# A change to a kernel

A Trainium2 kernel in raw Bass. Each change is traced through the code before it is run; then its result is given, and at the end why.

## The inputs

From the reference program:

~~~python
kernel_name = 'mk_seq_postln_d1_jaxref_r4_98ecc4'
~~~

The reference program's inputs, by name, type and shape:

~~~text
L0_attn_hidden: float32 [8, 512, 512]
L0_attn_time_decay: float32 [512]
L0_attn_time_first: float32 [512]
L0_attn_time_mix_key: float32 [1, 1, 512]
L0_attn_time_mix_value: float32 [1, 1, 512]
L0_attn_time_mix_receptance: float32 [1, 1, 512]
L0_attn_Wk: float32 [512, 512]
L0_attn_Wv: float32 [512, 512]
L0_attn_Wr: float32 [512, 512]
L0_attn_Wo: float32 [512, 512]
L0_ffn_router_w: float32 [8, 512]
L0_ffn_down_w: float32 [8, 16, 512]
L0_ffn_up_w: float32 [8, 512, 16]
~~~

## The kernel

This version passes the check below.

~~~python
from contextlib import ExitStack
import concourse.bass as bass
from concourse import mybir
F32 = mybir.dt.float32
F32R = mybir.dt.float32r
ALU = mybir.AluOpType
ACT = mybir.ActivationFunctionType
AX = mybir.AxisListType
NB, T, H = 8, 512, 512
C = H // 128
NT = T // 128
E, I = 8, 16
EI = E * I
HD = EI + E
U = NB * C
NEG = -1e38
EPS = 1e-5
NKT = 3
NRW = 7
TABLES = "natural_log_exp_and_others"
def rwkv_moe_postln(nc, x, xt, vec, wk, wv, wr, wo, dr, up, tri, out):
    with ExitStack() as ctx:
        def sb(name, shape, dt=F32):
            return ctx.enter_context(nc.sbuf_tensor(name, shape, dt))
        def bank(name, n=1):
            return ctx.enter_context(nc.psum_tensor(name, [128, 512 * n], F32))
        def sem(name):
            return ctx.enter_context(nc.semaphore(name))
        WKH, WKL = sb("WKH", [128, C, H], F32R), sb("WKL", [128, C, H], F32R)
        WVH, WVL = sb("WVH", [128, C, H], F32R), sb("WVL", [128, C, H], F32R)
        WRH, WRL = sb("WRH", [128, C, H], F32R), sb("WRL", [128, C, H], F32R)
        WO = sb("WO", [128, C, H])
        DR = sb("DR", [128, C, HD])
        UP = sb("UP", [128, H])
        IDN = sb("IDN", [128, 128])
        TRI = sb("TRI", [128, E * E])
        VEC = sb("VEC", [128, 5, C])
        CST = sb("CST", [128, 6, C])
        XT = sb("XT", [128, C, T + 1])
        XN = [sb(f"XN{i}", [128, NT, H]) for i in range(2)]
        D = sb("D", [128, C, T])
        KT = [sb(f"KT{i}", [128, T]) for i in range(NKT)]
        KH, KL = sb("KH", [128, C, T], F32R), sb("KL", [128, C, T], F32R)
        VH, VL = sb("VH", [128, C, T], F32R), sb("VL", [128, C, T], F32R)
        RH, RL = sb("RH", [128, C, T], F32R), sb("RL", [128, C, T], F32R)
        M = sb("M", [128, T + 1])
        EX = [sb(f"EX{i}", [128, 4, T]) for i in range(2)]
        NUM, DEN = sb("NUM", [128, T + 1]), sb("DEN", [128, T + 1])
        TT = [sb(f"TT{i}", [128, T]) for i in range(2)]
        NN = [sb(f"NN{i}", [128, T]) for i in range(2)]
        RW = [sb(f"RW{i}", [128, T]) for i in range(NRW)]
        X1T = sb("X1T", [128, C, T])
        S1, S2 = X1T[:, 0, :], X1T[:, 1, :]
        GT, EQ = X1T[:, 2, 0:256], X1T[:, 2, 256:512]
        HS = sb("HS", [128, NT, HD])
        AGT = sb("AGT", [128, T])
        GS = sb("GS", [128, 3, NT * E])
        GM = sb("GM", [128, 3, NT])
        ST, MV = sb("ST", [128, NT, 6]), sb("MV", [128, NT, 2])
        SUM, SQ, MU2 = sb("SUM", [128, NT]), sb("SQ", [128, NT]), sb("MU2", [128, NT])
        LV1, RS1, NM1 = sb("LV1", [128, NT]), sb("RS1", [128, NT]), sb("NM1", [128, NT])
        LV2, RS2, NM2 = sb("LV2", [128, NT]), sb("RS2", [128, NT]), sb("NM2", [128, NT])
        PK, PR = bank("PK"), bank("PR")
        PV = [bank("PV0"), bank("PV1")]
        PY = bank("PY", 2)
        PX = [bank("PX0"), bank("PX1")]
        TD, TF, NTD, CC, NCC = (CST[:, i, :] for i in range(5))
        ONE, EPC = CST[:, 5, 0:1], CST[:, 5, 1:2]
        def sems(names):
            return {n: sem("s_" + n) for n in names.split()}
        q = sems("vec ws0 ws1 ws2 wo dr up tri out0 out1 out2 out3 xt0 xt1 xt2 xt3 xn0 xn1 xn2 xn3 xm0 xm1 xm2 xm3 "
                 "cst cm idn etd td cc hw lw z0 z1 "
                 "d kt hi lo k v r m w rl ex1 ex2 den p dd num a bb c e ab n t g ln q f rw "
                 "wo_ res st ag lv rs nm nrm nrp tr x1t h hc gx gm gd gr gs gw gt ge gq ga gk gg "
                 "sa se sl sn sq sg sh agd agt agc up_ res2 mu2 sq2 lv2 rs2 nm2 nrm2")
        block = ctx.enter_context(nc.Block())
        SLOTS = range(U + 11)
        def unit(u):
            return 0 <= u < U
        def batch(b):
            return 0 <= b < NB
        @block.sync
        def _(eng):
            def load_xt(b, c):
                if b:
                    eng.wait_ge(q["kt"], 3 * C * (b - 1) + 2 * C + c + 1)
                eng.dma_start(XT[:, c, 1:T + 1], xt[b, 128 * c:128 * c + 128, :]).then_inc(q[f"xt{c}"], 16)
            def load_xn(b, n):
                if b >= 2:
                    eng.wait_ge(q[f"out{n}"], 16 * (b - 1))
                eng.dma_start(XN[b % 2][:, n, :], x[b, 128 * n:128 * n + 128, :])\
                   .then_inc(q[f"x{'nm'[b % 2]}{n}"], 16)
            def store(b, n):
                eng.wait_ge(q["nrm2"], NT * b + n + 1)
                eng.dma_start(out[b, 128 * n:128 * n + 128, :], XN[b % 2][:, n, :]).then_inc(q[f"out{n}"], 16)
            def load_w(dst, src, s):
                eng.dma_start(dst[:, :, :], src.rearrange("(c p) n -> p c n", p=128)).then_inc(q[s], 16)
            eng.dma_start(VEC[:, :, :], vec).then_inc(q["vec"], 16)
            load_xt(0, 0)
            load_xt(0, 1)
            load_w(X1T, wk, "ws0")
            load_xt(0, 2)
            load_xt(0, 3)
            load_w(XN[0], wv, "ws1")
            load_w(XN[1], wr, "ws2")
            load_w(WO, wo, "wo")
            load_w(DR, dr, "dr")
            eng.dma_start(UP[:, :], up).then_inc(q["up"], 16)
            eng.dma_start(TRI[:, :], tri).then_inc(q["tri"], 16)
            for i in range(2):
                eng.wait_ge(q["lw"], i + 2)
                for n in range(NT):
                    load_xn(i, n)
            for b in range(NB + 3):
                if b + 1 < NB:
                    for c in range(C):
                        load_xt(b + 1, c)
                if b >= 3:
                    for n in range(NT):
                        store(b - 3, n)
                        if b - 1 < NB:
                            load_xn(b - 1, n)
            for n in range(NT):
                eng.wait_ge(q[f"out{n}"], 16 * NB)
        @block.tensor
        def _(eng):
            def split(dst, weights, high, low, u, which):
                b, j = divmod(u, C)
                o = slice(128 * j, 128 * j + 128)
                wh, wl = weights
                if u == 0:
                    eng.wait_ge(q["hw"], which + 1)
                if j == 0:
                    eng.wait_ge(q["hi"], C * (3 * b + which + 1))
                for c in range(C):
                    eng.matmul(dst[:, :], wh[:, c, o], high[:, c, :], start=(c == 0), stop=False)
                if u == 0:
                    eng.wait_ge(q["lw"], which + 1)
                for c in range(C):
                    eng.matmul(dst[:, :], wl[:, c, o], high[:, c, :], start=False, stop=False)
                if j == 0:
                    eng.wait_ge(q["lo"], C * (3 * b + which + 1))
                for c in range(C):
                    last = eng.matmul(dst[:, :], wh[:, c, o], low[:, c, :], start=False, stop=(c == C - 1))
                return last
            def key(u):
                eng.wait_ge(q["rl"], 4 * u)
                split(PK, (WKH, WKL), KH, KL, u, 0).then_inc(q["k"], 1)
            def value(u):
                if u >= 2:
                    eng.wait_ge(q["c"], u - 1)
                split(PV[u % 2], (WVH, WVL), VH, VL, u, 1).then_inc(q["v"], 1)
            def rec(u):
                eng.wait_ge(q["n"], u)
                split(PR, (WRH, WRL), RH, RL, u, 2).then_inc(q["r"], 1)
            def project(t):
                b, n = divmod(t, NT)
                if n == 0:
                    eng.wait_ge(q["rw"], C * (b + 1))
                    eng.wait_ge(q["hc"], b)
                    if b == 0:
                        eng.wait_ge(q["wo"], 16)
                if n >= 2:
                    eng.wait_ge(q["res"], t - 1)
                for c in range(C):
                    last = eng.matmul(PY[:, 512 * (t % 2):512 * (t % 2) + 512],
                                      RW[(C * b + c) % NRW][:, 128 * n:128 * n + 128], WO[:, c, :],
                                      start=(c == 0), stop=(c == C - 1))
                last.then_inc(q["wo_"], 1)
            def turn(t):
                b, n = divmod(t, NT)
                if t == 0:
                    eng.wait_ge(q["idn"], 1)
                if n == 0:
                    eng.wait_ge(q["res2"], NT * b)
                if n >= 2:
                    eng.wait_ge(q["x1t"], t - 1)
                eng.wait_ge(q["nrp" if n % 2 else "nrm"], NT // 2 * b + n // 2 + 1)
                for c in range(C):
                    last = eng.transpose(PX[t % 2][:, 128 * c:128 * c + 128],
                                         XN[b % 2][:, n, 128 * c:128 * c + 128], IDN[:, :])
                last.then_inc(q["tr"], 1)
            def hidden(t):
                b, n = divmod(t, NT)
                if t == 0:
                    eng.wait_ge(q["dr"], 16)
                if n == 0:
                    eng.wait_ge(q["res"], NT * (b + 1))
                eng.wait_ge(q["x1t"], t + 1)
                o = 512 * (n // 2) + HD * (n % 2)
                for c in range(C):
                    last = eng.matmul(PY[:, o:o + HD], X1T[:, c, 128 * n:128 * n + 128], DR[:, c, :],
                                      start=(c == 0), stop=(c == C - 1))
                last.then_inc(q["h"], 1)
            def ffn_turn(b):
                eng.wait_ge(q["agd"], b + 1)
                for n in range(NT):
                    last = eng.transpose(PX[0][:, 128 * n:128 * n + 128], S2[:, 128 * n:128 * n + 128],
                                         IDN[:, :])
                last.then_inc(q["agt"], 1)
            def ffn_up(t):
                b, n = divmod(t, NT)
                if t == 0:
                    eng.wait_ge(q["up"], 16)
                eng.wait_ge(q["agc"], b + 1)
                if n >= 2:
                    eng.wait_ge(q["res2"], t - 1)
                eng.matmul(PX[(n + 1) % 2][:, :], AGT[:, 128 * n:128 * n + 128], UP[:, :],
                           start=True, stop=True).then_inc(q["up_"], 1)
            for s in SLOTS:
                b, j = divmod(s, C)
                t1, t2, t3 = (NT * (b - i) for i in (1, 2, 3))
                one, two, three = (batch(b - i) for i in (1, 2, 3))
                if unit(s):
                    key(s)
                if j == 2 and one:
                    project(t1)
                if j == 3 and one:
                    project(t1 + 2)
                if j == 0 and three:
                    ffn_up(t3 + 2)
                if unit(s):
                    value(s)
                if j == 2 and one:
                    project(t1 + 1)
                if j == 3 and two:
                    ffn_turn(b - 2)
                if j == 0 and three:
                    ffn_up(t3 + 3)
                if j == 0 and two:
                    project(t2 + 3)
                if unit(s):
                    rec(s)
                if j == 1 and two:
                    turn(t2)
                    turn(t2 + 1)
                    turn(t2 + 2)
                    hidden(t2)
                    turn(t2 + 3)
                    for n in range(1, NT):
                        hidden(t2 + n)
                if j == 3 and two:
                    ffn_up(t2)
                    ffn_up(t2 + 1)
        @block.scalar
        def _(eng):
            eng.preload_act_table_set(TABLES)
            def act(s, *a, **k):
                eng.activation(*a, **k).then_inc(q[s], 1)
            def decay_gates(u):
                j, w, ex = u % C, PK[:, :], EX[u % 2]
                eng.wait_ge(q["w"], u + 1)
                if u >= 2:
                    eng.wait_ge(q["a"], u - 1)
                    eng.wait_ge(q["g"], u - 1)
                if u == 0:
                    eng.wait_ge(q["cc"], 2)
                act("rl", ex[:, 0, :], w, ACT.Relu, bias=NCC[:, j:j + 1])
                act("rl", ex[:, 1, :], w, ACT.Relu, bias=CC[:, j:j + 1], scale=-1.0)
                act("rl", ex[:, 2, :], w, ACT.Relu)
                act("rl", ex[:, 3, :], w, ACT.Relu, scale=-1.0)
            def decay_exps(u):
                ex = EX[u % 2]
                eng.wait_ge(q["rl"], 4 * u + 2)
                act("ex1", ex[:, 0:2, :], ex[:, 0:2, :], ACT.Exp, scale=-1.0)
                eng.wait_ge(q["rl"], 4 * u + 4)
                act("ex2", ex[:, 2:4, :], ex[:, 2:4, :], ACT.Exp, scale=-1.0)
            def receptance(u):
                eng.wait_ge(q["r"], u + 1)
                if u >= 2:
                    eng.wait_ge(q["q"], u - 1)
                act("ab", TT[u % 2][:, :], PR[:, :], ACT.Abs)
                if u >= 2:
                    eng.wait_ge(q["rw"], u - 1)
                act("n", NN[u % 2][:, :], PR[:, :], ACT.Relu, scale=-1.0)
                eng.wait_ge(q["ab"], u + 1)
                act("t", TT[u % 2][:, :], TT[u % 2][:, :], ACT.Exp, scale=-1.0)
            def log_g(u):
                eng.wait_ge(q["g"], u + 1)
                act("ln", TT[u % 2][:, :], TT[u % 2][:, :], ACT.Ln)
            def factor(u):
                eng.wait_ge(q["q"], u + 1)
                act("f", NN[u % 2][:, :], NN[u % 2][:, :], ACT.Exp, scale=-1.0)
            def highs(b, which):
                dst, free = ((KH, "k"), (VH, "v"), (RH, "r"))[which]
                for c in range(C):
                    i = C * (3 * b + which) + c
                    eng.wait_ge(q["kt"], i + 1)
                    if c == 0:
                        eng.wait_ge(q[free], C * b)
                    act("hi", dst[:, c, :], KT[i % NKT][:, :], ACT.Copy)
            def rstd(b):
                eng.wait_ge(q["ag"], NT * (b + 1))
                act("lv", LV1[:, :], MV[:, :, 1], ACT.Ln, bias=EPC)
                eng.wait_ge(q["lv"], b + 1)
                eng.wait_ge(q["nrp"], NT // 2 * b)
                act("rs", RS1[:, :], LV1[:, :], ACT.Exp, scale=-0.5)
            def normalise(b):
                eng.wait_ge(q["nm"], b + 1)
                for n in range(0, NT, 2):
                    act("nrm", XN[b % 2][:, n, :], XN[b % 2][:, n, :], ACT.Identity,
                        bias=NM1[:, n:n + 1], scale=RS1[:, n:n + 1])
            def squares(b, i):
                eng.wait_ge(q["mu2"], 2 * b + i + 1)
                eng.wait_ge(q["agt"], b + 1)
                eng.wait_ge(q["lv2"], b)
                for n in (2 * i, 2 * i + 1):
                    act("sq2", X1T[:, n, :], XN[b % 2][:, n, :], ACT.Square, bias=MU2[:, n:n + 1],
                        accum_out=SQ[:, n:n + 1])
            def rstd2(b):
                eng.wait_ge(q["sq2"], NT * (b + 1))
                act("lv2", LV2[:, :], SQ[:, :], ACT.Ln, bias=EPC, scale=1.0 / H)
                eng.wait_ge(q["lv2"], b + 1)
                eng.wait_ge(q["nrm2"], NT * b)
                act("rs2", RS2[:, :], LV2[:, :], ACT.Exp, scale=-0.5)
            def turned(t):
                b, n = divmod(t, NT)
                eng.wait_ge(q["tr"], t + 1)
                if n == 0:
                    eng.wait_ge(q["agt"], b)
                act("x1t", X1T[:, :, 128 * n:128 * n + 128],
                    PX[t % 2][:, :].rearrange("p (c t) -> p c t", c=C), ACT.Copy)
            def ffn_copy(b):
                eng.wait_ge(q["h"], NT * (b + 1))
                eng.wait_ge(q["agd"], b)
                act("hc", HS[:, :, :].rearrange("p (a n) h -> p a (n h)", a=2),
                    PY[:, :].rearrange("p (a h) -> p a h", a=2)[:, :, 0:2 * HD], ACT.Copy)
            def ffn_in(b):
                hid = HS[:, :, 0:EI]
                s1, s2 = (s.rearrange("p (n h) -> p n h", n=NT) for s in (S1, S2))
                eng.wait_ge(q["hc"], b + 1)
                act("sa", s1, hid, ACT.Abs)
                act("sn", s2, hid, ACT.Relu, scale=-1.0)
                eng.wait_ge(q["sa"], b + 1)
                act("se", S1, S1, ACT.Exp, scale=-1.0)
                eng.wait_ge(q["gd"], b + 1)
                act("gx", GS[:, 0, :], GS[:, 0, :], ACT.Exp)
                eng.wait_ge(q["se"], b + 1)
                act("sl", S1, S1, ACT.Ln, bias=ONE)
            def ffn_mid(b):
                eng.wait_ge(q["sq"], b + 1)
                act("sg", S1, S1, ACT.Exp, scale=-1.0)
            def ffn_out(b):
                eng.wait_ge(q["agt"], b + 1)
                eng.wait_ge(q["up_"], NT * b)
                act("agc", AGT[:, :], PX[0][:, :], ACT.Copy)
            eng.wait_ge(q["vec"], 16)
            act("etd", NTD, VEC[:, 0, :], ACT.Exp)
            for i, (stage, high) in enumerate(((X1T, WKH), (XN[0], WVH), (XN[1], WRH))):
                eng.wait_ge(q[f"ws{i}"], 16)
                act("hw", high[:, :, :], stage[:, :, :], ACT.Copy)
                highs(0, i)
            for s in SLOTS:
                b, j = divmod(s, C)
                one, two, three = (batch(b - i) for i in (1, 2, 3))
                if unit(s - 2):
                    log_g(s - 2)
                if unit(s - 1):
                    receptance(s - 1)
                if unit(s - 2):
                    factor(s - 2)
                if j == 0 and b and batch(b):
                    highs(b, 2)
                if j == 2 and two:
                    ffn_copy(b - 2)
                    ffn_in(b - 2)
                if j == 1 and three:
                    rstd2(b - 3)
                if unit(s):
                    decay_gates(s)
                if j == 1 and two:
                    rstd(b - 2)
                if j == 3 and batch(b + 1):
                    highs(b + 1, 0)
                if unit(s):
                    decay_exps(s)
                if j == 0 and three:
                    squares(b - 3, 0)
                    squares(b - 3, 1)
                if j == 1 and two:
                    normalise(b - 2)
                if j == 1 and two:
                    for n in range(NT):
                        turned(NT * (b - 2) + n)
                if j == 2 and two:
                    ffn_mid(b - 2)
                if j == 3 and two:
                    ffn_out(b - 2)
                if j == 3 and batch(b + 1):
                    highs(b + 1, 1)
        @block.vector
        def _(eng):
            def scan_max(u):
                j = u % C
                eng.wait_ge(q["k"], u + 1)
                eng.wait_ge(q["w"], u)
                eng.tensor_tensor_scan(M[:, 1:T + 1], TD[:, j:j + 1].to_broadcast([128, T]), PK[:, :], NEG,
                                       ALU.add, ALU.max).then_inc(q["m"], 1)
            def lead(u):
                j = u % C
                eng.wait_ge(q["m"], u + 1)
                eng.scalar_tensor_tensor(out=PK[:, :], in0=PK[:, :], scalar=VEC[:, 1, j:j + 1],
                                         in1=M[:, 0:T], op0=ALU.add, op1=ALU.subtract).then_inc(q["w"], 1)
            def scan_den(u):
                ex = EX[u % 2]
                eng.wait_ge(q["ex1"], u + 1)
                eng.wait_ge(q["e"], u)
                eng.tensor_tensor_scan(DEN[:, 1:T + 1], ex[:, 0, :], ex[:, 1, :], 0.0, ALU.mult, ALU.add)\
                   .then_inc(q["den"], 1)
            def value_kept(u):
                ex = EX[u % 2]
                eng.wait_ge(q["v"], u + 1)
                eng.wait_ge(q["den"], u + 1)
                eng.tensor_tensor(ex[:, 1, :], ex[:, 1, :], PV[u % 2][:, :], ALU.mult).then_inc(q["p"], 1)
            def value_now(u):
                pv = PV[u % 2]
                eng.wait_ge(q["ex2"], u + 1)
                eng.tensor_tensor(pv[:, :], EX[u % 2][:, 3, :], pv[:, :], ALU.mult).then_inc(q["bb"], 1)
            def past_den(u):
                eng.wait_ge(q["den"], u + 1)
                eng.wait_ge(q["ex2"], u + 1)
                eng.tensor_tensor(DEN[:, 0:T], EX[u % 2][:, 2, :], DEN[:, 0:T], ALU.mult).then_inc(q["dd"], 1)
            def scan_num(u):
                ex = EX[u % 2]
                eng.wait_ge(q["rw"], u)
                eng.memset(NUM[:, 0:1], 0.0).then_inc(q["z1"], 1)
                eng.wait_ge(q["p"], u + 1)
                eng.tensor_tensor_scan(NUM[:, 1:T + 1], ex[:, 0, :], ex[:, 1, :], 0.0, ALU.mult, ALU.add)\
                   .then_inc(q["num"], 1)
            def past_num(u):
                eng.wait_ge(q["num"], u + 1)
                eng.wait_ge(q["z1"], u + 1)
                eng.tensor_tensor(NUM[:, 0:T], EX[u % 2][:, 2, :], NUM[:, 0:T], ALU.mult).then_inc(q["a"], 1)
            def numerator(u):
                eng.wait_ge(q["a"], u + 1)
                eng.wait_ge(q["bb"], u + 1)
                eng.tensor_tensor(NUM[:, 0:T], NUM[:, 0:T], PV[u % 2][:, :], ALU.add).then_inc(q["c"], 1)
            def gate(u):
                eng.wait_ge(q["e"], u + 1)
                eng.wait_ge(q["t"], u + 1)
                eng.scalar_tensor_tensor(out=TT[u % 2][:, :], in0=TT[u % 2][:, :], scalar=1.0, in1=EX[u % 2][:, 3, :],
                                         op0=ALU.add, op1=ALU.mult).then_inc(q["g"], 1)
            def weigh(u):
                b, j = divmod(u, C)
                eng.wait_ge(q["f"], u + 1)
                eng.wait_ge(q["c"], u + 1)
                if u >= NRW:
                    eng.wait_ge(q["wo_"], NT * ((u - NRW) // C + 1))
                eng.tensor_tensor(RW[u % NRW][:, :], NUM[:, 0:T], NN[u % 2][:, :], ALU.mult).then_inc(q["rw"], 1)
            def mix(b, which, c):
                i = C * (3 * b + which) + c
                eng.wait_ge(q["d"], C * b + c + 1)
                if i >= NKT:
                    eng.wait_ge(q["lo"], i - NKT + 1)
                eng.scalar_tensor_tensor(out=KT[i % NKT][:, :], in0=D[:, c, :], scalar=VEC[:, 2 + which, c:c + 1],
                                         in1=XT[:, c, 0:T], op0=ALU.mult, op1=ALU.add).then_inc(q["kt"], 1)
            def mixes(b, which):
                for c in range(C):
                    mix(b, which, c)
            def residual(t):
                b, n = divmod(t, NT)
                xn = XN[b % 2][:, n, :]
                eng.wait_ge(q[f"x{'nm'[b % 2]}{n}"], 16 * (b // 2 + 1))
                eng.wait_ge(q["wo_"], t + 1)
                eng.tensor_tensor(xn, xn, PY[:, 512 * (t % 2):512 * (t % 2) + 512], ALU.add).then_inc(q["res"], 1)
            def stats(t):
                b, n = divmod(t, NT)
                eng.wait_ge(q["res"], t + 1)
                eng.bn_stats(ST[:, n, :], XN[b % 2][:, n, :]).then_inc(q["st"], 1)
            def moments(t):
                b, n = divmod(t, NT)
                eng.wait_ge(q["st"], t + 1)
                if n == 0:
                    eng.wait_ge(q["lv"], b)
                eng.bn_aggr(MV[:, n, :], ST[:, n, :]).then_inc(q["ag"], 1)
            def offsets(b):
                eng.wait_ge(q["rs"], b + 1)
                eng.wait_ge(q["nrm"], NT // 2 * b)
                eng.wait_ge(q["nrp"], NT // 2 * b)
                eng.scalar_tensor_tensor(out=NM1[:, :], in0=MV[:, :, 0], scalar=-1.0, in1=RS1[:, :],
                                         op0=ALU.mult, op1=ALU.mult).then_inc(q["nm"], 1)
            def residual2(t):
                b, n = divmod(t, NT)
                xn = XN[b % 2][:, n, :]
                eng.wait_ge(q["up_"], t + 1)
                if n == 0:
                    eng.wait_ge(q["mu2"], 2 * b)
                eng.scalar_tensor_tensor(out=xn, in0=PX[(n + 1) % 2][:, :], scalar=1.0, in1=xn, op0=ALU.mult,
                                         op1=ALU.add, accum_out=SUM[:, n:n + 1]).then_inc(q["res2"], 1)
            def mean2(b, i):
                o = slice(2 * i, 2 * i + 2)
                eng.wait_ge(q["res2"], NT * b + 2 * i + 2)
                eng.wait_ge(q["nm2"], b)
                eng.tensor_scalar(MU2[:, o], SUM[:, o], -1.0 / H, None, ALU.mult).then_inc(q["mu2"], 1)
            def offsets2(b):
                eng.wait_ge(q["rs2"], b + 1)
                eng.wait_ge(q["mu2"], 2 * b + 2)
                eng.wait_ge(q["nrm2"], NT * b)
                eng.tensor_tensor(NM2[:, :], MU2[:, :], RS2[:, :], ALU.mult).then_inc(q["nm2"], 1)
            def row(k):
                return GS[:, k, :].rearrange("p (n e) -> p n e", n=NT)
            def over(a):
                return a.unsqueeze(2).to_broadcast([128, NT, E])
            def gate_max(b):
                lg = HS[:, :, EI:HD]
                eng.wait_ge(q["hc"], b + 1)
                eng.tensor_reduce(GM[:, 0, :], lg, AX.X, ALU.max).then_inc(q["gm"], 1)
            def gate_less(b):
                lg = HS[:, :, EI:HD]
                eng.wait_ge(q["gm"], b + 1)
                eng.tensor_tensor(row(0), lg, over(GM[:, 0, :]), ALU.subtract).then_inc(q["gd"], 1)
            def gate_top(b):
                def pick(k):
                    return row(1).unsqueeze(k).to_broadcast([128, NT, E, E])
                gt, eq = (g.rearrange("p (n e f) -> p n e f", n=NT, e=E) for g in (GT, EQ))
                tri = TRI[:, :].rearrange("p (e f) -> p e f", e=E).unsqueeze(1).to_broadcast([128, NT, E, E])
                def total():
                    eng.wait_ge(q["gx"], b + 1)
                    eng.tensor_reduce(GM[:, 1, :], row(0), AX.X, ALU.add).then_inc(q["gs"], 1)
                def inverse():
                    eng.wait_ge(q["gs"], b + 1)
                    eng.reciprocal(GM[:, 2, :], GM[:, 1, :]).then_inc(q["gr"], 1)
                def weights():
                    eng.wait_ge(q["gr"], b + 1)
                    eng.tensor_tensor(row(1), row(0), over(GM[:, 2, :]), ALU.mult).then_inc(q["gw"], 1)
                def equal():
                    eng.wait_ge(q["gw"], b + 1)
                    eng.tensor_tensor(eq, pick(2), pick(3), ALU.is_equal).then_inc(q["ge"], 1)
                def greater():
                    eng.tensor_tensor(gt, pick(2), pick(3), ALU.is_gt).then_inc(q["gt"], 1)
                def earlier():
                    if b == 0:
                        eng.wait_ge(q["tri"], 16)
                    eng.wait_ge(q["ge"], b + 1)
                    eng.tensor_tensor(eq, eq, tri, ALU.mult).then_inc(q["gq"], 1)
                def ahead():
                    eng.wait_ge(q["gq"], b + 1)
                    eng.wait_ge(q["gt"], b + 1)
                    eng.tensor_tensor(GT, GT, EQ, ALU.add).then_inc(q["ga"], 1)
                def rank():
                    eng.wait_ge(q["ga"], b + 1)
                    eng.tensor_reduce(row(2), gt, AX.X, ALU.add).then_inc(q["gk"], 1)
                def top():
                    eng.wait_ge(q["gk"], b + 1)
                    eng.scalar_tensor_tensor(out=GS[:, 2, :], in0=GS[:, 2, :], scalar=2.0, in1=GS[:, 1, :],
                                             op0=ALU.is_lt, op1=ALU.mult).then_inc(q["gg"], 1)
                return [total, inverse, weights, equal, greater, earlier, ahead, rank, top]
            def silu_log(b):
                eng.wait_ge(q["sl"], b + 1)
                eng.wait_ge(q["sn"], b + 1)
                eng.tensor_tensor(S1, S1, S2, ALU.add).then_inc(q["sq"], 1)
            def silu(b):
                s1 = S1.rearrange("p (n h) -> p n h", n=NT)
                eng.wait_ge(q["sg"], b + 1)
                eng.tensor_tensor(s1, s1, HS[:, :, 0:EI], ALU.mult).then_inc(q["sh"], 1)
            def silu_gate(b):
                eng.wait_ge(q["sh"], b + 1)
                eng.wait_ge(q["gg"], b + 1)
                a = S1.rearrange("p (n i) -> p n i", i=I)
                o = S2.rearrange("p (n i) -> p n i", i=I)
                eng.tensor_tensor(o, a, GS[:, 2, :].unsqueeze(2).to_broadcast([128, NT * E, I]), ALU.mult)\
                   .then_inc(q["agd"], 1)
            def slot(s):
                b, j = divmod(s, C)
                t1, t2, t3 = (NT * (b - i) for i in (1, 2, 3))
                top, two, three = batch(b - 1), batch(b - 2), batch(b - 3)
                def now(*fs):
                    return [(f, s) for f in fs if unit(s)]
                def past(*fs):
                    return [(f, s - 1) for f in fs if unit(s - 1)]
                def when(ok, *steps):
                    return list(steps) if ok else []
                def mixed(a, which, *cs):
                    return [(mix, a, which, c) for c in cs if a and batch(a)]
                weight = [(weigh, s - 2)] if unit(s - 2) else []
                if j == 0:
                    return (when(three, (residual2, t3), (residual2, t3 + 1), (mean2, b - 3, 0))
                            + past(scan_den) + mixed(b, 2, 0) + now(scan_max, lead)
                            + past(value_kept) + mixed(b, 2, 1) + past(value_now, past_den) + mixed(b, 2, 2)
                            + weight + past(scan_num) + mixed(b, 2, 3)
                            + when(three, (residual2, t3 + 2)) + past(past_num)
                            + when(three, (residual2, t3 + 3)) + past(numerator)
                            + when(three, (mean2, b - 3, 1)) + when(two, (residual, t2 + 2)) + past(gate))
                if j == 1:
                    return (when(two, (residual, t2 + 3), (stats, t2), (stats, t2 + 1)) + when(three, (offsets2, b - 3))
                            + now(scan_max, lead) + when(two, (stats, t2 + 2), (stats, t2 + 3))
                            + past(scan_den) + when(two, *((moments, t2 + n) for n in range(NT)))
                            + past(value_kept, value_now, past_den) + when(two, (offsets, b - 2))
                            + weight + past(scan_num, past_num, numerator, gate))
                if j == 2:
                    gates = [(f,) for f in gate_top(b - 2)] if two else []
                    big = past(value_now, past_den) + weight + past(scan_num, past_num, numerator, gate)
                    body = []
                    for n in range(max(len(gates), len(big))):
                        body += big[n:n + 1] + gates[n:n + 1]
                    return (past(scan_den) + when(two, (gate_max, b - 2)) + past(value_kept)
                            + when(two, (gate_less, b - 2)) + now(scan_max, lead) + body
                            + when(two, (silu_log, b - 2)) + when(top, (residual, t1), (residual, t1 + 1))
                            + when(two, (silu, b - 2), (silu_gate, b - 2)))
                return (past(scan_den, value_kept) + now(scan_max, lead) + mixed(b + 1, 0, 0) + past(value_now)
                        + mixed(b + 1, 0, 1) + past(past_den) + mixed(b + 1, 0, 2) + weight
                        + mixed(b + 1, 0, 3) + past(scan_num) + mixed(b + 1, 1, 0) + past(past_num)
                        + mixed(b + 1, 1, 1) + past(numerator) + mixed(b + 1, 1, 2) + past(gate)
                        + mixed(b + 1, 1, 3))
            eng.memset(M[:, 0:1], NEG).then_inc(q["z0"], 1)
            eng.memset(DEN[:, 0:1], 0.0).then_inc(q["z0"], 1)
            eng.memset(ONE, 1.0).then_inc(q["z0"], 1)
            eng.memset(EPC, EPS).then_inc(q["z0"], 1)
            eng.wait_ge(q["z0"], 4)
            eng.wait_ge(q["etd"], 1)
            eng.tensor_scalar(TD, NTD, -1.0, None, ALU.mult).then_inc(q["td"], 1)
            eng.wait_ge(q["td"], 1)
            eng.tensor_tensor(CC, TD, VEC[:, 1, :], ALU.add).then_inc(q["cc"], 1)
            eng.wait_ge(q["cc"], 1)
            eng.tensor_scalar(NCC, CC, -1.0, None, ALU.mult).then_inc(q["cc"], 1)
            stages = ((X1T, WKH, WKL), (XN[0], WVH, WVL), (XN[1], WRH, WRL))
            for i, (stage, high, low) in enumerate(stages):
                mixes(0, i)
                eng.wait_ge(q["hw"], i + 1)
                eng.tensor_tensor(low[:, :, :], stage[:, :, :], high[:, :, :].bitcast(F32), ALU.subtract)\
                   .then_inc(q["lw"], 1)
            for s in SLOTS:
                for f, *a in slot(s):
                    f(*a)
        @block.gpsimd
        def _(eng):
            def difference(b, c):
                if b == 0 and c == 0:
                    eng.wait_ge(q["cm"], 1)
                eng.wait_ge(q[f"xt{c}"], 16 * (b + 1))
                if b:
                    eng.wait_ge(q["kt"], 3 * C * (b - 1) + 2 * C + c + 1)
                eng.tensor_tensor(D[:, c, :], XT[:, c, 1:T + 1], XT[:, c, 0:T], ALU.subtract).then_inc(q["d"], 1)
            def lows(b, which):
                hi, lo = ((KH, KL), (VH, VL), (RH, RL))[which]
                for c in range(C):
                    i = C * (3 * b + which) + c
                    eng.wait_ge(q["hi"], i + 1)
                    eng.tensor_tensor(lo[:, c, :], KT[i % NKT][:, :], hi[:, c, :].bitcast(F32), ALU.subtract)\
                       .then_inc(q["lo"], 1)
            def denominator(u):
                eng.wait_ge(q["dd"], u + 1)
                eng.wait_ge(q["ex2"], u + 1)
                eng.wait_ge(q["bb"], u + 1)
                e2 = EX[u % 2][:, 3, :]
                eng.tensor_tensor(e2, DEN[:, 0:T], e2, ALU.add).then_inc(q["e"], 1)
            def exponent(u):
                eng.wait_ge(q["ln"], u + 1)
                eng.wait_ge(q["n"], u + 1)
                eng.tensor_tensor(NN[u % 2][:, :], TT[u % 2][:, :], NN[u % 2][:, :], ALU.add)\
                   .then_inc(q["q"], 1)
            def normalise(b):
                eng.wait_ge(q["nm"], b + 1)
                for n in range(1, NT, 2):
                    xn = XN[b % 2][:, n, :]
                    eng.tensor_scalar(xn, xn, RS1[:, n:n + 1], NM1[:, n:n + 1], ALU.mult, ALU.add)\
                       .then_inc(q["nrp"], 1)
            def normalise2(b):
                eng.wait_ge(q["nm2"], b + 1)
                for n in range(NT):
                    xn = XN[b % 2][:, n, :]
                    eng.tensor_scalar(xn, xn, RS2[:, n:n + 1], NM2[:, n:n + 1], ALU.mult, ALU.add)\
                       .then_inc(q["nrm2"], 1)
            eng.memset(XT[:, :, 0:1], 0.0).then_inc(q["cm"], 1)
            for c in range(C):
                difference(0, c)
            for i in range(3):
                lows(0, i)
            eng.memset(IDN[:, :], 0.0).then_inc(q["cm"], 1)
            eng.wait_ge(q["cm"], 2)
            eng.affine_select(out=IDN[:, :], in_=IDN[:, :], compare_op=ALU.not_equal, fill=1.0, base=0,
                              pattern=[[-1, 128]], channel_multiplier=1).then_inc(q["idn"], 1)
            for s in SLOTS:
                b, j = divmod(s, C)
                if unit(s - 2):
                    exponent(s - 2)
                if j == 0 and b and batch(b):
                    lows(b, 2)
                if j == 1 and batch(b - 3):
                    normalise2(b - 3)
                if j in (1, 2) and batch(b + 1):
                    difference(b + 1, 2 * j - 2)
                    difference(b + 1, 2 * j - 1)
                if j == 3 and batch(b + 1):
                    lows(b + 1, 0)
                if unit(s - 1):
                    denominator(s - 1)
                if j == 1 and batch(b - 2):
                    normalise(b - 2)
                if j == 3 and batch(b + 1):
                    lows(b + 1, 1)
def kernel(L0_attn_hidden, L0_attn_time_decay, L0_attn_time_first, L0_attn_time_mix_key,
           L0_attn_time_mix_value, L0_attn_time_mix_receptance, L0_attn_Wk, L0_attn_Wv, L0_attn_Wr,
           L0_attn_Wo, L0_ffn_router_w, L0_ffn_down_w, L0_ffn_up_w):
    import numpy as np
    import concourse.bacc as bacc
    from concourse.bass_utils import run_bass_kernel_spmd
    x = np.ascontiguousarray(L0_attn_hidden)
    rows = [np.asarray(a).reshape(C, 128) for a in
            (L0_attn_time_decay, L0_attn_time_first, L0_attn_time_mix_key, L0_attn_time_mix_value,
             L0_attn_time_mix_receptance)]
    down = np.asarray(L0_ffn_down_w).reshape(EI, H)
    arrays = {
        "x": x,
        "xt": np.ascontiguousarray(x.transpose(0, 2, 1)),
        "vec": np.ascontiguousarray(np.stack(rows).transpose(2, 0, 1)),
        "wk": np.ascontiguousarray(L0_attn_Wk),
        "wv": np.ascontiguousarray(L0_attn_Wv),
        "wr": np.ascontiguousarray(L0_attn_Wr),
        "wo": np.ascontiguousarray(L0_attn_Wo),
        "dr": np.ascontiguousarray(np.concatenate([down, np.asarray(L0_ffn_router_w)]).T),
        "up": np.ascontiguousarray(np.asarray(L0_ffn_up_w).transpose(0, 2, 1).reshape(EI, H)),
        "tri": np.broadcast_to(np.tril(np.ones((E, E), np.float32), -1).reshape(1, E * E), (128, E * E)).copy(),
    }
    nc = bacc.Bacc("TRN2", target_bir_lowering=False, num_devices=1)
    args = [nc.dram_tensor("in_" + n, a.shape, mybir.dt.from_np(a.dtype), kind="ExternalInput").ap()
            for n, a in arrays.items()]
    out = nc.dram_tensor("out_0", (NB, T, H), F32, kind="ExternalOutput").ap()
    rwkv_moe_postln(nc, *args, out)
    r = run_bass_kernel_spmd(nc, [{"in_" + n: a for n, a in arrays.items()}], core_ids=[0])
    return r.results[0]["out_0"]
~~~

## The check

Each version is built for the chip and then run in the instruction-level simulator with its race detector on. The run must end, and the outputs must be finite and agree with the reference within bounds. A version can fail by a data race, a semaphore race, a deadlock, NaN or inf, wrong values, a read of memory that it has not written, or a refusal by the build. The simulator fills memory that was never written with NaN and refuses most reads of bytes that still belong to an earlier tile.

## Change 1, to the kernel above

~~~diff
--- before.py
+++ after.py
@@ -66,6 +66,8 @@
         PX = [bank("PX0"), bank("PX1")]
         TD, TF, NTD, CC, NCC = (CST[:, i, :] for i in range(5))
         ONE, EPC = CST[:, 5, 0:1], CST[:, 5, 1:2]
+        def full(b, which, c):
+            return D[:, c, :] if which == 2 else KT[(C * (2 * b + which) + c) % NKT][:, :]
         def sems(names):
             return {n: sem("s_" + n) for n in names.split()}
         q = sems("vec ws0 ws1 ws2 wo dr up tri out0 out1 out2 out3 xt0 xt1 xt2 xt3 xn0 xn1 xn2 xn3 xm0 xm1 xm2 xm3 "
@@ -213,32 +215,29 @@
                 one, two, three = (batch(b - i) for i in (1, 2, 3))
                 if unit(s):
                     key(s)
+                if j == 2 and two:
+                    for n in range(NT):
+                        turn(t2 + n)
+                        if n:
+                            hidden(t2 + n - 1)
+                    hidden(t2 + 3)
+                if j == 3 and one:
+                    project(t1 + 1)
+                if j == 0 and three:
+                    ffn_up(t3 + 2)
+                    ffn_up(t3 + 3)
+                if j == 1 and two:
+                    project(t2 + 3)
+                if unit(s):
+                    value(s)
+                if j == 3 and two:
+                    ffn_turn(b - 2)
+                if j == 0 and two:
+                    project(t2 + 2)
+                if unit(s):
+                    rec(s)
                 if j == 2 and one:
                     project(t1)
-                if j == 3 and one:
-                    project(t1 + 2)
-                if j == 0 and three:
-                    ffn_up(t3 + 2)
-                if unit(s):
-                    value(s)
-                if j == 2 and one:
-                    project(t1 + 1)
-                if j == 3 and two:
-                    ffn_turn(b - 2)
-                if j == 0 and three:
-                    ffn_up(t3 + 3)
-                if j == 0 and two:
-                    project(t2 + 3)
-                if unit(s):
-                    rec(s)
-                if j == 1 and two:
-                    turn(t2)
-                    turn(t2 + 1)
-                    turn(t2 + 2)
-                    hidden(t2)
-                    turn(t2 + 3)
-                    for n in range(1, NT):
-                        hidden(t2 + n)
                 if j == 3 and two:
                     ffn_up(t2)
                     ffn_up(t2 + 1)
@@ -282,13 +281,13 @@
                 eng.wait_ge(q["q"], u + 1)
                 act("f", NN[u % 2][:, :], NN[u % 2][:, :], ACT.Exp, scale=-1.0)
             def highs(b, which):
-                dst, free = ((KH, "k"), (VH, "v"), (RH, "r"))[which]
+                high, free = ((KH, "k"), (VH, "v"), (RH, "r"))[which]
                 for c in range(C):
                     i = C * (3 * b + which) + c
                     eng.wait_ge(q["kt"], i + 1)
                     if c == 0:
                         eng.wait_ge(q[free], C * b)
-                    act("hi", dst[:, c, :], KT[i % NKT][:, :], ACT.Copy)
+                    act("hi", high[:, c, :], full(b, which, c), ACT.Copy)
             def rstd(b):
                 eng.wait_ge(q["ag"], NT * (b + 1))
                 act("lv", LV1[:, :], MV[:, :, 1], ACT.Ln, bias=EPC)
@@ -361,9 +360,6 @@
                     factor(s - 2)
                 if j == 0 and b and batch(b):
                     highs(b, 2)
-                if j == 2 and two:
-                    ffn_copy(b - 2)
-                    ffn_in(b - 2)
                 if j == 1 and three:
                     rstd2(b - 3)
                 if unit(s):
@@ -379,10 +375,11 @@
                     squares(b - 3, 1)
                 if j == 1 and two:
                     normalise(b - 2)
-                if j == 1 and two:
+                if j == 2 and two:
                     for n in range(NT):
                         turned(NT * (b - 2) + n)
-                if j == 2 and two:
+                    ffn_copy(b - 2)
+                    ffn_in(b - 2)
                     ffn_mid(b - 2)
                 if j == 3 and two:
                     ffn_out(b - 2)
@@ -448,11 +445,12 @@
                     eng.wait_ge(q["wo_"], NT * ((u - NRW) // C + 1))
                 eng.tensor_tensor(RW[u % NRW][:, :], NUM[:, 0:T], NN[u % 2][:, :], ALU.mult).then_inc(q["rw"], 1)
             def mix(b, which, c):
-                i = C * (3 * b + which) + c
                 eng.wait_ge(q["d"], C * b + c + 1)
-                if i >= NKT:
-                    eng.wait_ge(q["lo"], i - NKT + 1)
-                eng.scalar_tensor_tensor(out=KT[i % NKT][:, :], in0=D[:, c, :], scalar=VEC[:, 2 + which, c:c + 1],
+                if which < 2:
+                    i = C * (2 * b + which) + c
+                    if i >= NKT:
+                        eng.wait_ge(q["lo"], C * (3 * ((i - NKT) // (2 * C))) + (i - NKT) % (2 * C) + 1)
+                eng.scalar_tensor_tensor(out=full(b, which, c), in0=D[:, c, :], scalar=VEC[:, 2 + which, c:c + 1],
                                          in1=XT[:, c, 0:T], op0=ALU.mult, op1=ALU.add).then_inc(q["kt"], 1)
             def mixes(b, which):
                 for c in range(C):
@@ -576,29 +574,31 @@
                 if j == 0:
                     return (when(three, (residual2, t3), (residual2, t3 + 1), (mean2, b - 3, 0))
                             + past(scan_den) + mixed(b, 2, 0) + now(scan_max, lead)
-                            + past(value_kept) + mixed(b, 2, 1) + past(value_now, past_den) + mixed(b, 2, 2)
-                            + weight + past(scan_num) + mixed(b, 2, 3)
-                            + when(three, (residual2, t3 + 2)) + past(past_num)
-                            + when(three, (residual2, t3 + 3)) + past(numerator)
-                            + when(three, (mean2, b - 3, 1)) + when(two, (residual, t2 + 2)) + past(gate))
+                            + mixed(b, 2, 1) + past(value_kept) + mixed(b, 2, 2) + past(past_den, value_now)
+                            + mixed(b, 2, 3) + weight + past(scan_num) + when(two, (residual, t2 + 1)) + past(past_num)
+                            + when(three, (residual2, t3 + 2)) + past(numerator)
+                            + when(three, (residual2, t3 + 3)) + past(gate)
+                            + when(three, (mean2, b - 3, 1)))
                 if j == 1:
-                    return (when(two, (residual, t2 + 3), (stats, t2), (stats, t2 + 1)) + when(three, (offsets2, b - 3))
-                            + now(scan_max, lead) + when(two, (stats, t2 + 2), (stats, t2 + 3))
-                            + past(scan_den) + when(two, *((moments, t2 + n) for n in range(NT)))
-                            + past(value_kept, value_now, past_den) + when(two, (offsets, b - 2))
-                            + weight + past(scan_num, past_num, numerator, gate))
+                    return (past(scan_den) + when(two, (residual, t2 + 2), (stats, t2), (stats, t2 + 1))
+                            + now(scan_max, lead) + when(two, (stats, t2 + 2)) + past(value_kept)
+                            + when(three, (offsets2, b - 3))
+                            + past(past_den, value_now) + when(two, (residual, t2 + 3)) + past(scan_num)
+                            + when(two, (stats, t2 + 3)) + past(past_num)
+                            + when(two, *((moments, t2 + n) for n in range(NT)))
+                            + weight + past(numerator) + when(two, (offsets, b - 2)) + past(gate))
                 if j == 2:
                     gates = [(f,) for f in gate_top(b - 2)] if two else []
-                    big = past(value_now, past_den) + weight + past(scan_num, past_num, numerator, gate)
+                    big = past(scan_num, past_num, numerator, gate)
                     body = []
                     for n in range(max(len(gates), len(big))):
                         body += big[n:n + 1] + gates[n:n + 1]
-                    return (past(scan_den) + when(two, (gate_max, b - 2)) + past(value_kept)
-                            + when(two, (gate_less, b - 2)) + now(scan_max, lead) + body
-                            + when(two, (silu_log, b - 2)) + when(top, (residual, t1), (residual, t1 + 1))
-                            + when(two, (silu, b - 2), (silu_gate, b - 2)))
-                return (past(scan_den, value_kept) + now(scan_max, lead) + mixed(b + 1, 0, 0) + past(value_now)
-                        + mixed(b + 1, 0, 1) + past(past_den) + mixed(b + 1, 0, 2) + weight
+                    return (past(scan_den, value_kept) + now(scan_max, lead) + past(past_den, value_now) + weight
+                            + when(two, (gate_max, b - 2), (gate_less, b - 2)) + body
+                            + when(two, (silu_log, b - 2), (silu, b - 2), (silu_gate, b - 2)))
+                return (past(scan_den, value_kept) + when(top, (residual, t1)) + now(scan_max, lead)
+                        + mixed(b + 1, 0, 0) + past(past_den)
+                        + mixed(b + 1, 0, 1) + past(value_now) + mixed(b + 1, 0, 2) + weight
                         + mixed(b + 1, 0, 3) + past(scan_num) + mixed(b + 1, 1, 0) + past(past_num)
                         + mixed(b + 1, 1, 1) + past(numerator) + mixed(b + 1, 1, 2) + past(gate)
                         + mixed(b + 1, 1, 3))
@@ -629,14 +629,14 @@
                     eng.wait_ge(q["cm"], 1)
                 eng.wait_ge(q[f"xt{c}"], 16 * (b + 1))
                 if b:
-                    eng.wait_ge(q["kt"], 3 * C * (b - 1) + 2 * C + c + 1)
+                    eng.wait_ge(q["lo"], 3 * C * (b - 1) + 2 * C + c + 1)
                 eng.tensor_tensor(D[:, c, :], XT[:, c, 1:T + 1], XT[:, c, 0:T], ALU.subtract).then_inc(q["d"], 1)
             def lows(b, which):
                 hi, lo = ((KH, KL), (VH, VL), (RH, RL))[which]
                 for c in range(C):
                     i = C * (3 * b + which) + c
                     eng.wait_ge(q["hi"], i + 1)
-                    eng.tensor_tensor(lo[:, c, :], KT[i % NKT][:, :], hi[:, c, :].bitcast(F32), ALU.subtract)\
+                    eng.tensor_tensor(lo[:, c, :], full(b, which, c), hi[:, c, :].bitcast(F32), ALU.subtract)\
                        .then_inc(q["lo"], 1)
             def denominator(u):
                 eng.wait_ge(q["dd"], u + 1)
~~~

### Trace

1. The diff in order.
 - `full(b, which, c)`: which 2 now lives in `D[:, c, :]`; which 0 and 1 use the `KT` ring indexed by `C*(2b+which)+c`.
 - Tensor slots: `turn`/`hidden` move from j 1 to j 2; the four `project` calls move to j 2, 3, 0, 1; both late `ffn_up` go before `value` (PY, PX0, PX1, `wo_`, `tr`, `h`, `up_`).
 - `highs`: source becomes `full`.
 - Scalar: `turned` moves to j 2, with `ffn_copy`, `ffn_in`, `ffn_mid` after it.
 - `mix`: new destination and new `lo` wait.
 - Vector `slot`: all four orders change (`residual`, `stats`, `weigh`, `scan_num`, `past_den`, `value_now`).
 - Gpsimd: `difference` waits on `lo` instead of `kt`; `lows` reads `full`.

2. KT ring. Does the new wait name the last reader of the slot? Ring index i maps to `lo` number `C*(3*((i-3)//8)) + (i-3)%8 + 1`. At i=3 it is lo>=1, the subtraction for tile 0. At i=8 (b=1, which 0, c 0) it is 0+5+1=6, tile 5 of batch 0, and 8%3 = 5%3 = 2. At i=11 it is 12+0+1=13, ring tile 8, which is lo number 13 (batch 1, which 0, c 0). The mapping is right. The reader on the scalar side finished first, because `lows` waits on `hi`.

3. D in place. `mix(b, 2, c)` reads and writes the same D row elementwise, fp32 in SBUF with an exact overlay. The two-tensor form has no 2-port mode by the Trainium skill's VectorE page, so no split halves arise. `mix(b,0,c)` and `mix(b,1,c)` read D earlier on the same queue. The scalar reads after `kt`, gpsimd after `hi`, and `difference(b+1, c)` waits for lo >= 12b+8+c+1, exactly that row's subtraction. For b+1=1, c=0 the value is 9, and `lows(0, 2)` runs in the gpsimd prologue. XT is reloaded after the same `kt` as before, and its other reader `difference` came before the mixes through `d`. This closes.

4. PY. Batch B: `project` 4B in slot 4B+6, 4B+1 in 4B+7, 4B+2 in 4B+8, 4B+3 in 4B+9. For B=0 that is slots 6, 7, 8, 9. `residual` 0 is in slot 7, 1 in slot 8, 2 and 3 in slot 9. `project(2)` waits res>=1 and `project(3)` waits res>=2, met in slots 7 and 8. `hidden` of batch 0 in slot 10 waits res>=4, met in slot 9; `project(4)` at the end of slot 10 waits hc>=1, from `ffn_copy(0)` in slot 10. The bank order holds.

5. PX. In slot 10 the tensor queue is key, turn 0, turn 1, hidden 0, turn 2 and so on. Turn 2 waits x1t>=1, which comes from `turned(0)` after `decay_gates(10)`. That needs w>=11, hence `key(10)`, already issued ahead of the turns. No cycle there. `hidden` waits x1t >= t+1 for each tile, so X1T is filled first.

6. RW reuse. `weigh(7)` in slot 9 waits wo_>=4, from `project(3)`, which sits before `value(9)` and needs only res>=2. `weigh(11)` in slot 13 waits wo_>=8. Both are reachable as far as the tensor side goes.

7. The order of `weigh` against `scan_num`. `scan_num(u)` begins `eng.wait_ge(q["rw"], u)` and then clears and rewrites NUM. The only increment of `rw` is in `weigh`, one each, so rw>=u needs `weigh(u-1)`. In slot s the calls are `scan_num(s-1)` and `weigh(s-2)`: the wait in slot s needs the very `weigh` of slot s. Which comes first in each branch?
 - j 0: `mixed(b, 2, 3) + weight + past(scan_num)`: weigh first.
 - j 2: `past(past_den, value_now) + weight + ... + body`, and body starts at scan_num: weigh first.
 - j 3: `weight + mixed(b + 1, 0, 3) + past(scan_num)`: weigh first.
 - j 1: `when(two, (residual, t2 + 3)) + past(scan_num) + ... + past(past_num) + ... + weight + past(numerator)`: scan_num first.

8. Run j 1 by hand. Slot 1: `scan_num(0)` waits rw>=0, and `unit(-1)` is false, so it goes. Slot 2: `weigh(0)` gives rw=1, `scan_num(1)` needs 1. Slot 3: `weigh(1)` gives 2, needed 2. Slot 4: `weigh(2)` gives 3, `scan_num(3)` needs 3. Slot 5 (b=1, j=1): `scan_num(4)` waits rw>=4. The count is 3. The fourth increment belongs to `weigh(3)`, later in slot 5 on the same vector stream. Could another engine supply it? No line outside `weigh` increments `rw`. Could the engine pass over the wait? VectorE is strict FIFO by the Trainium skill's page on TensorE, so `weigh(3)` cannot overtake. The vector stream halts with rw at 3.

9. Does anything stop earlier? In slots 0 to 4 `two` and `three` are false, so no `gate_max`, `gate_less`, `gate_top` or residual runs; `top` is true in slot 4 but only the j 3 branch uses it. `past_den` ahead of `value_now` keeps its own waits on `den` and `ex2`; `value_now` follows `value_kept`, which waited on `v`. `denominator` waits for `dd`, `ex2` and `bb` alike. No new buffer is allocated and the operands keep their memories and dtypes, so the build gets no new ground for refusal.

10. Consequence. After the halt, `past_num(4)` and `gate(4)` never run. The scalar's `decay_gates(6)` waits for a>=5 and stays, and the tensor and gpsimd queues run dry behind it. Output stores never become due, and sync waits on `nrm2`. The buffer changes of steps 2 to 5 hold; the vector's self-wait in slot 5 is met on every schedule, so a hang is forecast.

Verdict before the run: it deadlocks (chance of passing: 2 in 100).

### Result

The version deadlocked.

~~~text
DeadlockException: Deadlock detected!
simulate(): machine quiescent with 43 timeline(s) still parked — deadlock:
  core 0 I-2360: parked on SemWait { wait: SyncWait { sync_type: semaphore, id: 157, ant_name: Some("s_g"), wait_mode: sem_ge_imm, wait_value: Some(5), wait_reg: None }, receive_overhead_ns: 8 }
  core 0 I-3727: parked on SemWait { wait: SyncWait { sync_type: semaphore, id: 161, ant_name: Some("s_rw"), wait_mode: sem_ge_imm, wait_value: Some(4), wait_reg: None }, receive_overhead_ns: 7 }
  core 0 I-512: parked on SemWait { wait: SyncWait { sync_type: semaphore, id: 152, ant_name: Some("s_c"), wait_mode: sem_ge_imm, wait_value: Some(5), wait_reg: None }, receive_overhead_ns: 29 }
[cut]
~~~

## Trying a fix

Steps 7 and 8 found this: `s_rw` 4 is `scan_num(4)` ahead of `weigh(3)`. `s_g` 5 fits `log_g(4)`, which the scalar reaches before `decay_gates(6)`; `s_c` 5 fits `value(6)`. The list is cut. The j 1 order must put `weight` before `scan_num`.

~~~diff
--- before.py
+++ after.py
@@ -584,8 +584,8 @@
                             + now(scan_max, lead) + when(two, (stats, t2 + 2)) + past(value_kept)
                             + when(three, (offsets2, b - 3))
-                            + past(past_den, value_now) + when(two, (residual, t2 + 3)) + past(scan_num)
+                            + past(past_den, value_now) + when(two, (residual, t2 + 3)) + weight + past(scan_num)
                             + when(two, (stats, t2 + 3)) + past(past_num)
                             + when(two, *((moments, t2 + n) for n in range(NT)))
-                            + weight + past(numerator) + when(two, (offsets, b - 2)) + past(gate))
+                            + past(numerator) + when(two, (offsets, b - 2)) + past(gate))
                 if j == 2:
                     gates = [(f,) for f in gate_top(b - 2)] if two else []
~~~

All four branches now run `weigh(s-2)` before `scan_num(s-1)`. In slot 9 `weigh(7)` needs wo_>=4 from `project(3)`, which needs only res>=2, and `residual(3)` ahead of it already needs the same count. `factor(7)` precedes `rstd(0)`, so no cycle is seen. The remaining risk is a hidden race: `mix(b, 2, c)` overwrites D after same-queue reads with no `kt` wait, although this kernel guards other such reuses. Chance of passing: 77 in 100.

The patched version passed the check.

The run confirms that the two-line move lets the kernel finish with outputs in bounds; the patched version was not run on a chip. It cures the fault and keeps every wait. It gives up the late place of `weight` in the j 1 order, so `weigh(s - 2)` now stands ahead of `scan_num(s - 1)` and the last `stats`. The race feared on D was not reported. No second place needs mending.

## Why change 1 failed

The rule comes from the code: a wait in one program-ordered stream cannot be met by a later instruction of that stream. Before the change, j 1 had `weight + past(scan_num, past_num, numerator, gate)`, so the increment always preceded the wait. A chip would hang too, since the Trainium skill's TensorE page describes the VectorE queue as strict FIFO; it was not run there.

The trace in hindsight. Steps 7 and 8 decided it, and their counts hold.

Step 10 is false in its account of where the other streams stop. "`decay_gates(6)` waits for a>=5 and stays": the scalar stream meets `log_g(4)` first in slot 6 and stops there on `g` at 5. The tensor stream is not held behind the scalar: `value(6)` stops on `c` at 5, and that count needs `numerator(4)`, which stands behind the halted `scan_num(4)` in the vector stream. "sync waits on `nrm2`": sync stops earlier, in its loop trip b=2, at `load_xt(3, 0)`, which needs `kt` at 3*4*2+2*4+0+1 = 33 while `kt` has reached 24.

The PY, PX, RW, D and KT changes stand in the patched version, so the simulator accepts the closures of steps 2 to 6.

To carry over. When calls are reordered within one engine's stream, check each wait on a semaphore that the same stream increments: in every branch, the call giving the needed increment must come first. For each branch, run the first trip in which the wait value is not met trivially.
